# A change to a kernel

A Trainium2 kernel in raw Bass. Each change is traced through the code before it is run; then its result is given, and at the end why.

## The inputs

From the reference program:

~~~python
kernel_name = 'mk_xattn_ffn_d1_seqx_r4_385b17'
~~~

The reference program's inputs, by name, type and shape:

~~~text
x: float32 [8, 256, 256]
ctx_1024: float32 [8, 256, 256]
L0_xattn_w_q: float32 [256, 256]
L0_xattn_w_k: float32 [256, 256]
L0_xattn_w_v: float32 [256, 256]
L0_ffn_base_W: float32 [256, 256]
L0_ffn_base_b: float32 [256]
L0_ffn_disc_mu: float32 [8, 256]
L0_ffn_disc_sigma: float32 [8, 256]
L0_ffn_down_W: float32 [8, 256, 64]
L0_ffn_down_b: float32 [8, 64]
L0_ffn_up_W: float32 [8, 64, 256]
L0_ffn_up_b: float32 [8, 256]
L0_ffn_conv_W: float32 [8, 256, 256]
L0_ffn_conv_b: float32 [8, 256]
~~~

## The kernel

This version passes the check below. Parts that the changes do not touch are left out, as marked.

~~~python
import numpy as np
import concourse.bass as bass
from concourse import mybir
from contextlib import ExitStack
def xattn_ffn_program(nc, x, xT, ctxT, wqT, wkT, wv, base_wT, mu_T, sigma_T,
                      down_w, down_bT, up_aug, conv_wT, conv_b, base_b, out):
    f32 = mybir.dt.float32
    f32r = mybir.dt.float32r
    bf16 = mybir.dt.bfloat16
    u32 = mybir.dt.uint32
    ALU = mybir.AluOpType
    ACT = mybir.ActivationFunctionType
    AX = mybir.AxisListType
    P = 128
    B, S, D = x.shape
    E, R = down_w.shape[0], down_w.shape[2]
    KD = D // P
    QT = S // P
    SC = P * (1 + 2)
    EPS = 1e-5
    MASKED = -1e30
    HI, LO = 0, 1
    WARM = 10
    ctx = ExitStack()
    with ctx:
        def sb(name, shape, dt=f32):
            return ctx.enter_context(nc.sbuf_tensor(name, shape, dt))
        def pb(name, shape=(P, 512)):
            return ctx.enter_context(nc.psum_tensor(name, list(shape), f32))
        def sem(name):
            return ctx.enter_context(nc.semaphore(name))
        x_sb = sb("x_sb", [P, B, QT, D])
        xT_sb = sb("xT_sb", [P, B, KD, S])
# ... lines 34 to 37 left out
        wb_sb = sb("wb_sb", [P, KD, D])
        mu_sb = sb("mu_sb", [P, KD, E])
        sg_sb = sb("sg_sb", [P, KD, E])
        dw_sb = sb("dw_sb", [P, E, KD, R])
        up_sb = sb("up_sb", [P, E, KD, P])
        cw_sb = sb("cw_sb", [P, E, KD, D])
        row_bias = sb("row_bias", [P, E, D])
        base_row = sb("base_row", [P, D])
        bd_aug = sb("bd_aug", [P, E])
# ... lines 47 to 50 left out
        ones_col = sb("ones_col", [P, 1])
# ... lines 52 to 56 left out
        wbs = [sb(f"wbs{h}", [P, KD, D], f32r) for h in (HI, LO)]
        dws = sb("dws", [P, E, 2, KD, R], f32r)
# ... lines 59 to 65 left out
        tab_c = sb("tab_c", [P, KD, E])
        loss_c = sb("loss_c", [1, E])
        xs = sb("xs", [P, 2, 2, KD, S], f32r)
# ... lines 69 to 93 left out
        best = sb("best", [1, B, 8])
        pick = sb("pick", [1, B, 8], u32)
        dsel = sb("dsel", [P, 2, KD, P], f32r)
        bsel = sb("bsel", [P, 1])
        h_f = sb("h_f", [P, S])
        hs = sb("hs", [P, 2, S], f32r)
        ps_t, ps_v, ps_s, ps_o, ps_z, ps_h = [pb(n) for n in ("ps_t", "ps_v", "ps_s", "ps_o", "ps_z", "ps_h")]
# ... lines 101 to 105 left out
        h_ps = ps_h[:, 0:S]
        l_ps = ps_h[0:1, S:S + E]
        y_ps = [t[:, :].rearrange("p (t d) -> p t d", t=QT) for t in ps_y]
        fold_bank = [ps_h, ps_y[1], ps_y[0]]
        FB = len(fold_bank)
        wq_in, wk_in, wv_in, wb_in = sem("wq_in"), sem("wk_in"), sem("wv_in"), sem("wb_in")
        disc_in, down_in, bias_in = sem("disc_in"), sem("down_in"), sem("bias_in")
# ... lines 113 to 118 left out
        names = ("warm_ok id0 id_ok idh0 idh_ok mask0 mask_ok pow_ok ones_ok dpad_ok upad_ok bd0 bd_ok bias0 bias_ok "
                 "wq_summed wq_meaned wqc_ok mc_ready mc_hi mc_lo wv_hi wv_lo wb_hi wb_lo dw_hi dw_lo "
                 "sg2_ok iv_ok muiv_ok tab_ok lossc_ready lossc_ok u_ready u_sum u_hi u_lo "
                 "x_hi x_lo c_hi c_lo t_ready t_hi t_lo v_ready v_hi v_lo st1_ok mom1_ok var1_ok rs1_ok "
                 "s_ready max_ok nmax_ok exp_ok pt_ready pt_hi pt_lo o_ready rinv_ok x2_ok st2_ok mom2_ok "
                 "var2_ok negm_ok rs2_ok nm2_ok z_ok z_ready z_hi z_sq z_lo l_ready nloss_ok best_ok pick_ok dsel_ok bsel_ok "
                 "h_ready relu_ok h_hi h_lo base_ready y_ready fin_ok").split()
        q = {n: sem(n) for n in names}
        def raw(ap):
            return ap.bitcast(f32)
        block = ctx.enter_context(nc.Block())
        @block.sync
        def _(sp):
            def weights(dst, src, done):
                sp.dma_start(dst[:, :, :], src.rearrange("(k p) n -> p k n", p=P)).then_inc(done, 16)
            def transposed(dst, src, b, done):
                sp.dma_start(dst[:, b, :, :], src[b].rearrange("(k p) s -> p k s", p=P)).then_inc(done[b], 16)
            def natural(b):
                sp.dma_start(x_sb[:, b, :, :], x[b].rearrange("(t p) d -> p t d", p=P)).then_inc(x_in[b], 16)
            def batch(b):
                transposed(xT_sb, xT, b, xT_in)
                transposed(cT_sb, ctxT, b, cT_in)
                natural(b)
            def fold_weights(j):
                es = slice(4 * j, 4 * j + 4)
                sp.dma_start(up_sb[:, es, :, 0:R + 1],
                             up_aug[es].rearrange("e (k p) r -> p e k r", p=P)).then_inc(up_in[j], 16)
                for i in (2 * j, 2 * j + 1):
                    sp.dma_start(cw_sb[:, 2 * i:2 * i + 2, :, :],
                                 conv_wT[2 * i:2 * i + 2].rearrange("e (k p) o -> p e k o", p=P)).then_inc(conv_in[i], 16)
            weights(wqT_sb, wqT, wq_in)
            weights(wkT_sb, wkT, wk_in)
            transposed(cT_sb, ctxT, 0, cT_in)
            weights(wv_sb, wv, wv_in)
            transposed(xT_sb, xT, 0, xT_in)
            transposed(cT_sb, ctxT, 1, cT_in)
            natural(0)
            transposed(xT_sb, xT, 1, xT_in)
            natural(1)
            sp.wait_ge(q["upad_ok"], 1)
            fold_weights(0)
            sp.wait_ge(q["bias0"], 1)
            sp.dma_start(row_bias[R:R + 1, :, :], conv_b.rearrange("(a e) d -> a e d", a=1)).then_inc(bias_in, 16)
            sp.dma_start(base_row[R:R + 1, :], base_b.rearrange("(a d) -> a d", a=1)).then_inc(bias_in, 16)
            batch(2)
            fold_weights(1)
            weights(wb_sb, base_wT, wb_in)
            sp.dma_start(mu_sb[:, :, :], mu_T.rearrange("(k p) e -> p k e", p=P)).then_inc(disc_in, 16)
            sp.dma_start(sg_sb[:, :, :], sigma_T.rearrange("(k p) e -> p k e", p=P)).then_inc(disc_in, 16)
            sp.dma_start(dw_sb[:, :, :, :], down_w.rearrange("e (k p) r -> p e k r", p=P)).then_inc(down_in, 16)
            sp.wait_ge(q["bd0"], 2)
            sp.dma_start(bd_aug[0:R, :], down_bT).then_inc(q["bd_ok"], 16)
            for b in range(3, B):
                batch(b)
            for b in range(B):
                sp.wait_ge(q["fin_ok"], b + 1)
                sp.dma_start(out[b].rearrange("(t p) d -> p t d", p=P), x2[:, b, :, :]).then_inc(stored, 16)
            sp.wait_ge(stored, 16 * B)
        @block.gpsimd
        def _(pool):
            g = nc.gpsimd
            def sub_lo(lo, src, hi, done):
                g.tensor_tensor(lo, src, raw(hi), ALU.subtract).then_inc(done, 1)
            def x_lo(b):
                pool.wait_ge(q["x_hi"], b + 1)
                sub_lo(xs[:, b % 2, LO, :, :], xT_sb[:, b, :, :], xs[:, b % 2, HI, :, :], q["x_lo"])
            def c_lo(b):
                pool.wait_ge(q["c_hi"], b + 1)
                sub_lo(cs[:, b % 2, LO, :, :], cT_sb[:, b, :, :], cs[:, b % 2, HI, :, :], q["c_lo"])
            def rstd1(b):
                pool.wait_ge(q["mom1_ok"], QT * (b + 2))
                if b >= 2:
                    pool.wait_ge(q["rs1_ok"], b // 2)
                g.tensor_scalar(var1[:, :], mom1[:, b:b + 2, :, 1], float(D), EPS * D, ALU.mult, ALU.add).then_inc(q["var1_ok"], 1)
                pool.wait_ge(q["var1_ok"], b // 2 + 1)
                g.tensor_tensor(rs1[:, b:b + 2, :], var1[:, :], half_neg[:, :], ALU.pow).then_inc(q["rs1_ok"], 1)
            def rstd2(b):
                pool.wait_ge(q["mom2_ok"], QT * (b + 1))
                if b >= 1:
                    pool.wait_ge(q["rs2_ok"], b)
                    pool.wait_ge(q["nm2_ok"], b)
                g.tensor_scalar(var2[:, :], mom2[:, b, :, 1], 1.0, EPS, ALU.mult, ALU.add).then_inc(q["var2_ok"], 1)
                g.tensor_scalar(negm[:, :], mom2[:, b, :, 0], -1.0, 0.0, ALU.mult, ALU.add).then_inc(q["negm_ok"], 1)
                pool.wait_ge(q["var2_ok"], b + 1)
                g.tensor_tensor(rs2[:, b, :], var2[:, :], half_neg[:, 0:QT], ALU.pow).then_inc(q["rs2_ok"], 1)
                pool.wait_ge(q["rs2_ok"], b + 1)
                pool.wait_ge(q["negm_ok"], b + 1)
                g.tensor_tensor(nm2[:, b, :], negm[:, :], rs2[:, b, :], ALU.mult).then_inc(q["nm2_ok"], 1)
            def normalize(b):
                pool.wait_ge(q["nm2_ok"], b + 1)
                pool.wait_ge(q["x2_ok"], QT * (b + 1))
                if b >= 1:
                    pool.wait_ge(q["z_ready"], b)
                for t in range(QT):
                    g.tensor_scalar(z[:, t, :], x2[:, b, t, :], rs2[:, b, t:t + 1], nm2[:, b, t:t + 1],
                                    ALU.mult, ALU.add).then_inc(q["z_ok"], 1)
            def select_down(b):
                pool.wait_ge(q["pick_ok"], b + 1)
                e = pool.value_load(pick[0:1, b, 0:1], min_val=0, max_val=E - 1)
                if b == 0:
                    pool.wait_ge(q["dw_lo"], 1)
                    pool.wait_ge(q["bd_ok"], 16)
                    pool.wait_ge(q["dpad_ok"], 1)
                else:
                    pool.wait_ge(q["h_ready"], b)
                    pool.wait_ge(q["h_hi"], b)
                g.tensor_copy(dsel[:, :, :, 0:R], raw(dws[:, bass.ds(e, 1), :, :, :])).then_inc(q["dsel_ok"], 1)
                g.tensor_copy(bsel[:, :], bd_aug[:, bass.ds(e, 1)]).then_inc(q["bsel_ok"], 1)
            def h_lo(b):
                pool.wait_ge(q["relu_ok"], b + 1)
                pool.wait_ge(q["h_hi"], b + 1)
                sub_lo(hs[:, LO, :], h_f[:, :], hs[:, HI, :], q["h_lo"])
            g.memset(half_neg[:, :], -0.5).then_inc(q["pow_ok"], 1)
            pool.wait_ge(q["pow_ok"], 1)
            g.memset(up_sb[:, :, :, R + 1:P], 0.0).then_inc(q["upad_ok"], 1)
            x_lo(0)
            g.memset(row_bias[:, :, :], 0.0).then_inc(q["bias0"], 1)
            g.memset(ident_h[:, :], 0.0).then_inc(q["idh0"], 1)
            g.memset(mask_h[:, :], 0.0).then_inc(q["mask0"], 1)
            g.memset(ident[:, :], 0.0).then_inc(q["id0"], 1)
# ... lines 239 to 244 left out
            pool.wait_ge(q["id0"], 1)
            g.affine_select(out=ident[:, :], in_=ident[:, :], compare_op=ALU.not_equal, fill=1.0, base=0,
                            pattern=[[-1, P]], channel_multiplier=1).then_inc(q["id_ok"], 1)
            x_lo(1)
            rstd1(0)
            g.memset(bd_aug[:, :], 0.0).then_inc(q["bd0"], 1)
            pool.wait_ge(q["bd0"], 1)
            g.memset(bd_aug[R:R + 1, :], 1.0).then_inc(q["bd0"], 1)
            pool.wait_ge(q["bd0"], 2)
            g.memset(raw(dsel[:, :, :, :]), 0.0).then_inc(q["dpad_ok"], 1)
            for i in range(0, B + 2):
                if 1 <= i <= B:
                    rstd2(i - 1)
                    normalize(i - 1)
                if i >= 2:
                    select_down(i - 2)
                if i + 2 < B:
                    x_lo(i + 2)
                if i >= 2:
                    h_lo(i - 2)
                if i == 1:
                    pool.wait_ge(q["wb_hi"], 1)
                    sub_lo(wbs[LO][:, :, :], wb_sb[:, :, :], wbs[HI][:, :, :], q["wb_lo"])
                if i + 2 < B:
                    c_lo(i + 2)
                    if i % 2 == 1:
                        rstd1(i + 1)
        @block.scalar
        def _(act):
            a = nc.scalar
            def copy_hi(hi, src, done):
                a.activation(hi, src, ACT.Copy).then_inc(done, 1)
            def x_hi(b):
                act.wait_ge(xT_in[b], 16)
                if b >= 2:
                    act.wait_ge(q["t_ready"], b - 1)
                copy_hi(xs[:, b % 2, HI, :, :], xT_sb[:, b, :, :], q["x_hi"])
            def c_hi(b):
                act.wait_ge(cT_in[b], 16)
                if b >= 2:
                    act.wait_ge(q["s_ready"], b - 1)
                copy_hi(cs[:, b % 2, HI, :, :], cT_sb[:, b, :, :], q["c_hi"])
            def t_hi(b):
                act.wait_ge(q["t_ready"], b + 1)
                copy_hi(ts[:, HI, :, :], t_ps, q["t_hi"])
            def v_hi(b):
                act.wait_ge(q["v_ready"], b + 1)
                if b >= 2:
                    act.wait_ge(q["o_ready"], b - 1)
                copy_hi(vs[:, b % 2, HI, :, :], v_ps, q["v_hi"])
            def exps(b):
                act.wait_ge(q["nmax_ok"], b + 1)
                if b >= 1:
                    act.wait_ge(q["pt_ready"], b)
                a.activation(prob[:, 0:P], ps_s[:, 0:P], ACT.Exp, bias=nmax[:, b, 0:1], scale=rs1[:, b, 0:1],
                             accum_out=rsum[:, b, 0:1]).then_inc(q["exp_ok"], 1)
                a.activation(prob[:, P:SC], ps_s[:, P:SC], ACT.Exp, bias=nmax[:, b, 1:2], scale=rs1[:, b, 1:2],
                             accum_out=rsum[:, b, 1:2]).then_inc(q["exp_ok"], 1)
            def pt_hi(b):
                act.wait_ge(q["pt_ready"], b + 1)
                if b >= 1:
                    act.wait_ge(q["o_ready"], b)
                copy_hi(pts[:, HI, :], ps_s[:, 0:SC], q["pt_hi"])
            def relu(b):
                act.wait_ge(q["h_ready"], b + 1)
                act.wait_ge(q["bsel_ok"], b + 1)
                if b >= 1:
                    act.wait_ge(q["h_lo"], b)
                a.activation(h_f[:, :], h_ps, ACT.Relu, bias=bsel[:, 0:1]).then_inc(q["relu_ok"], 1)
                if b >= 1:
                    act.wait_ge(q["y_ready"], b)
                a.activation(hs[:, HI, :], h_ps, ACT.Relu, bias=bsel[:, 0:1]).then_inc(q["h_hi"], 1)
            def z_hi(b):
                act.wait_ge(q["z_ready"], b + 1)
                if b >= 2:
                    act.wait_ge(q["h_ready"], b - 1)
                for k in range(KD):
                    a.activation(zs[:, b % 2, HI, k, :], z_ps[:, k, :], ACT.Copy,
                                 accum_out=pooled[:, b, k:k + 1]).then_inc(q["z_hi"], 1)
                for k in range(KD):
                    if b + k >= 1:
                        act.wait_ge(q["z_sq"], KD * b + k)
                    a.activation(sq[:, :], z_ps[:, k, :], ACT.Square,
                                 accum_out=pooled[:, b, KD + k:KD + k + 1]).then_inc(q["z_sq"], 1)
            def u_hi(j):
                act.wait_ge(q["u_sum"], j + 1)
                copy_hi(us[:, 2 * j:2 * j + 2, HI, :], u_f[:, j % 2, :, :], q["u_hi"])
            c_hi(0)
            act.wait_ge(wv_in, 16)
            copy_hi(wvs[HI][:, :, :], wv_sb[:, :, :], q["wv_hi"])
            x_hi(0)
            act.wait_ge(q["mc_ready"], 1)
            copy_hi(mc[HI][:, :, :], t_ps, q["mc_hi"])
            c_hi(1)
            v_hi(0)
            x_hi(1)
            t_hi(0)
            v_hi(1)
            for i in range(0, B + 2):
                if i + 2 < B:
                    x_hi(i + 2)
                    c_hi(i + 2)
                if i < B:
                    exps(i)
                if i + 1 < B:
                    t_hi(i + 1)
                if i == 0:
                    u_hi(0)
                if i < B:
                    pt_hi(i)
                if i >= 2:
                    relu(i - 2)
                if i == 0:
                    u_hi(1)
                    u_hi(2)
                if i == 1:
                    u_hi(3)
                    act.wait_ge(wb_in, 16)
                    copy_hi(wbs[HI][:, :, :], wb_sb[:, :, :], q["wb_hi"])
                if 1 <= i <= B:
                    z_hi(i - 1)
                if i == 1:
                    act.wait_ge(down_in, 16)
                    copy_hi(dws[:, :, HI, :, :], dw_sb[:, :, :, :], q["dw_hi"])
                if 1 <= i and i + 1 < B:
                    v_hi(i + 1)
        @block.vector
        def _(dve):
            v = nc.vector
            def sub_lo(lo, src, hi, done):
                v.tensor_tensor(lo, src, raw(hi), ALU.subtract).then_inc(done, 1)
            def moments(src, stats, mom, b, st_ok, mom_ok):
                for t in range(QT):
                    v.bn_stats(stats[:, b % 2, t, :], src[:, b, t, :]).then_inc(st_ok, 1)
                for t in range(QT):
                    dve.wait_ge(st_ok, QT * b + t + 1)
                    v.bn_aggr(mom[:, b, t, :], stats[:, b % 2, t, :]).then_inc(mom_ok, 1)
            def moments1(b):
                dve.wait_ge(x_in[b], 16)
                if b >= 2:
                    dve.wait_ge(q["mom1_ok"], QT * (b - 1))
                moments(x_sb, stats1, mom1, b, q["st1_ok"], q["mom1_ok"])
            def argmin(b):
                dve.wait_ge(q["l_ready"], b + 1)
                v.tensor_tensor(nloss[:, b, :], l_ps, loss_c[:, :], ALU.add).then_inc(q["nloss_ok"], 1)
                dve.wait_ge(q["nloss_ok"], b + 1)
                v.max(best[:, b, :], nloss[:, b, :]).then_inc(q["best_ok"], 1)
                dve.wait_ge(q["best_ok"], b + 1)
                v.max_index(pick[:, b, :], best[:, b, :], nloss[:, b, :]).then_inc(q["pick_ok"], 1)
            def row_max(b):
                dve.wait_ge(q["s_ready"], b + 1)
                v.reduce_max(rmax[:, b, 0:1], ps_s[:, 0:P], AX.X).then_inc(q["max_ok"], 1)
                v.reduce_max(rmax[:, b, 1:2], ps_s[:, P:SC], AX.X).then_inc(q["max_ok"], 1)
                dve.wait_ge(q["max_ok"], QT * (b + 1))
                dve.wait_ge(q["rs1_ok"], b // 2 + 1)
                v.scalar_tensor_tensor(out=nmax[:, b, :], in0=rmax[:, b, :], scalar=-1.0, in1=rs1[:, b, :],
                                       op0=ALU.mult, op1=ALU.mult).then_inc(q["nmax_ok"], 1)
            def t_lo(b):
                dve.wait_ge(q["t_hi"], b + 1)
                sub_lo(ts[:, LO, :, :], t_ps, ts[:, HI, :, :], q["t_lo"])
            def v_lo(b):
                dve.wait_ge(q["v_hi"], b + 1)
                sub_lo(vs[:, b % 2, LO, :, :], v_ps, vs[:, b % 2, HI, :, :], q["v_lo"])
            def pt_lo(b):
                dve.wait_ge(q["pt_hi"], b + 1)
                sub_lo(pts[:, LO, :], ps_s[:, 0:SC], pts[:, HI, :], q["pt_lo"])
            def z_lo(b):
                dve.wait_ge(q["z_sq"], KD * (b + 1))
                sub_lo(zs[:, b % 2, LO, :, :], z_ps, zs[:, b % 2, HI, :, :], q["z_lo"])
            def residual(b):
                dve.wait_ge(q["exp_ok"], QT * (b + 1))
                v.reciprocal(rinv[:, b, :], rsum[:, b, :]).then_inc(q["rinv_ok"], 1)
                dve.wait_ge(q["rinv_ok"], b + 1)
                dve.wait_ge(q["o_ready"], b + 1)
                for t in range(QT):
                    v.scalar_tensor_tensor(out=x2[:, b, t, :], in0=o_ps[:, t, :], scalar=rinv[:, b, t:t + 1],
                                           in1=x_sb[:, b, t, :], op0=ALU.mult, op1=ALU.add).then_inc(q["x2_ok"], 1)
            def moments2(b):
                dve.wait_ge(q["x2_ok"], QT * (b + 1))
                if b >= 2:
                    dve.wait_ge(q["mom2_ok"], QT * (b - 1))
                moments(x2, stats2, mom2, b, q["st2_ok"], q["mom2_ok"])
            def finish(b):
                dve.wait_ge(q["y_ready"], b + 1)
                dve.wait_ge(q["z_ok"], QT * (b + 1))
                v.tensor_tensor(x2[:, b, :, :], y_ps[b % 2], x2[:, b, :, :], ALU.add).then_inc(q["fin_ok"], 1)
            def fold_sum(j):
                dve.wait_ge(q["u_ready"], j + 1)
                if j >= 2:
                    dve.wait_ge(q["u_lo"], j - 1)
                bank = fold_bank[j % FB][:, :].rearrange("p (e d) -> p e d", e=2)
                v.tensor_tensor(u_f[:, j % 2, :, :], bank, row_bias[:, 2 * j:2 * j + 2, :], ALU.add).then_inc(q["u_sum"], 1)
            def fold_lo(j):
                dve.wait_ge(q["u_hi"], j + 1)
                sub_lo(us[:, 2 * j:2 * j + 2, LO, :], u_f[:, j % 2, :, :], us[:, 2 * j:2 * j + 2, HI, :], q["u_lo"])
            def bias_row():
                dve.wait_ge(bias_in, 32)
                v.tensor_tensor(row_bias[R:R + 1, :, :], row_bias[R:R + 1, :, :],
                                base_row[R:R + 1, :].rearrange("p (a d) -> p a d", a=1).broadcast_to((1, E, D)),
                                ALU.add).then_inc(q["bias_ok"], 1)
                dve.wait_ge(q["bias_ok"], 1)
            def discriminator():
                dve.wait_ge(disc_in, 32)
                v.tensor_tensor(sg2[:, :, :], sg_sb[:, :, :], sg_sb[:, :, :], ALU.mult).then_inc(q["sg2_ok"], 1)
                dve.wait_ge(q["sg2_ok"], 1)
                v.reciprocal(inv_var[:, :, :], sg2[:, :, :]).then_inc(q["iv_ok"], 1)
                dve.wait_ge(q["iv_ok"], 1)
                v.tensor_tensor(mu_iv[:, :, :], mu_sb[:, :, :], inv_var[:, :, :], ALU.mult).then_inc(q["muiv_ok"], 1)
                dve.wait_ge(q["muiv_ok"], 1)
                v.tensor_scalar(tab_m2[:, :, :], inv_var[:, :, :], -1.0 / S, None, ALU.mult).then_inc(q["tab_ok"], 1)
                v.tensor_scalar(tab_m1[:, :, :], mu_iv[:, :, :], 2.0 / S, None, ALU.mult).then_inc(q["tab_ok"], 1)
                v.scalar_tensor_tensor(out=tab_c[:, :, :], in0=mu_iv[:, :, :], scalar=-1.0, in1=mu_sb[:, :, :],
                                       op0=ALU.mult, op1=ALU.mult).then_inc(q["tab_ok"], 1)
            v.memset(ones_col[:, :], 1.0).then_inc(q["ones_ok"], 1)
            v.memset(warm[:, :], 0.0).then_inc(q["warm_ok"], 1)
            dve.wait_ge(wq_in, 16)
# ... lines 461 to 464 left out
            for k in range(KD):
                v.tensor_scalar(wqc[:, k, :], wqT_sb[:, k, :], wq_sum[:, k:k + 1], None,
                                ALU.subtract).then_inc(q["wqc_ok"], 1)
            def c_lo(b):
                dve.wait_ge(q["c_hi"], b + 1)
                sub_lo(cs[:, b % 2, LO, :, :], cT_sb[:, b, :, :], cs[:, b % 2, HI, :, :], q["c_lo"])
            c_lo(0)
            dve.wait_ge(q["wv_hi"], 1)
            sub_lo(wvs[LO][:, :, :], wv_sb[:, :, :], wvs[HI][:, :, :], q["wv_lo"])
            dve.wait_ge(q["mc_hi"], 1)
            sub_lo(mc[LO][:, :, :], t_ps, mc[HI][:, :, :], q["mc_lo"])
            moments1(0)
            c_lo(1)
            v_lo(0)
            t_lo(0)
            moments1(1)
            v_lo(1)
            for i in range(0, B + 2):
                if i >= 2:
                    argmin(i - 2)
                if i < B:
                    row_max(i)
                if i == 0:
                    bias_row()
                if i + 1 < B:
                    t_lo(i + 1)
                if i == 0:
                    fold_sum(0)
                if i < B:
                    pt_lo(i)
                if i == 0:
                    fold_lo(0)
                    fold_sum(1)
                    fold_lo(1)
                if i + 2 < B:
                    moments1(i + 2)
                if i == 1:
                    fold_sum(3)
                    discriminator()
                if 1 <= i <= B:
                    z_lo(i - 1)
                if i == 1:
                    dve.wait_ge(q["lossc_ready"], 1)
                    v.tensor_copy(loss_c[:, :], l_ps).then_inc(q["lossc_ok"], 1)
                    dve.wait_ge(q["lossc_ok"], 1)
                if i < B:
                    residual(i)
                    moments2(i)
                if i == 0:
                    fold_sum(2)
                    fold_lo(2)
                if 1 <= i and i + 1 < B:
                    v_lo(i + 1)
                if i == 1:
                    fold_lo(3)
                    dve.wait_ge(q["dw_hi"], 1)
                    sub_lo(dws[:, :, LO, :, :], dw_sb[:, :, :, :], dws[:, :, HI, :, :], q["dw_lo"])
                if i >= 2:
                    finish(i - 2)
        @block.tensor
        def _(pe):
            t = nc.tensor
            def mm(dst, lhsT, rhs, start, stop):
                return t.matmul(dst, lhsT, rhs, start=start, stop=stop, skip_group_check=True)
            def mm_split(dst, lhs, rhs, start, stop):
                mm(dst, lhs[LO], rhs[HI], start, False)
                mm(dst, lhs[HI], rhs[LO], False, False)
                return mm(dst, lhs[HI], rhs[HI], False, stop)
            def halves(tile, *at):
                return [tile[(slice(None),) + at[:-1] + (h,) + tuple(at[-1])] for h in (HI, LO)]
            def project_t(b):
                pe.wait_ge(q["x_lo"], b + 1)
                if b == 0:
                    pe.wait_ge(q["mc_lo"], 1)
                else:
                    pe.wait_ge(q["t_lo"], b)
                for m in range(KD):
                    for k in range(KD):
                        last = mm_split(t_ps[:, m, :], [mc[h][:, k, m * P:(m + 1) * P] for h in (HI, LO)],
                                        [xs[:, b % 2, h, k, :] for h in (HI, LO)], k == 0, k == KD - 1)
                last.then_inc(q["t_ready"], 1)
            def project_v(b):
                pe.wait_ge(q["c_lo"], b + 1)
                if b == 0:
                    pe.wait_ge(q["wv_lo"], 1)
                else:
                    pe.wait_ge(q["v_lo"], b)
                for m in range(QT):
                    for k in range(KD):
                        last = mm_split(v_ps[:, m, :], [cs[:, b % 2, h, k, m * P:(m + 1) * P] for h in (HI, LO)],
                                        [wvs[h][:, k, :] for h in (HI, LO)], k == 0, k == KD - 1)
                last.then_inc(q["v_ready"], 1)
# ... lines 557 to 573 left out
            def transpose_p(b):
                pe.wait_ge(q["exp_ok"], QT * (b + 1))
                if b == 0:
                    pe.wait_ge(q["id_ok"], 1)
                for j in range(SC // P):
                    last = t.transpose(ps_s[:, j * P:(j + 1) * P], prob[:, j * P:(j + 1) * P], ident[:, :])
                last.then_inc(q["pt_ready"], 1)
            def attend(b):
                pe.wait_ge(q["pt_lo"], b + 1)
                pe.wait_ge(q["v_lo"], b + 1)
                if b >= 1:
                    pe.wait_ge(q["x2_ok"], QT * b)
                for m, j, k, first, stop in ((0, 0, 0, True, True), (1, 1, 0, True, False), (1, 2, 1, False, True)):
                    last = mm_split(o_ps[:, m, :], [pts[:, h, j * P:(j + 1) * P] for h in (HI, LO)],
                                    [vs[:, b % 2, h, k, :] for h in (HI, LO)], first, stop)
                last.then_inc(q["o_ready"], 1)
            def transpose_z(b):
                pe.wait_ge(q["z_ok"], QT * (b + 1))
                if b >= 1:
                    pe.wait_ge(q["z_lo"], b)
                for k in range(KD):
                    for m in range(QT):
                        last = t.transpose(z_ps[:, k, m * P:(m + 1) * P], z[:, m, k * P:(k + 1) * P], ident[:, :])
                last.then_inc(q["z_ready"], 1)
            def base(b):
                pe.wait_ge(q["z_lo"], b + 1)
                if b == 0:
                    pe.wait_ge(q["wb_lo"], 1)
                    pe.wait_ge(q["u_sum"], E // 2)
                if b >= 2:
                    pe.wait_ge(q["fin_ok"], b - 1)
                for m in range(QT):
                    for k in range(KD):
                        mm_split(y_ps[b % 2][:, m, :],
                                 [zs[:, b % 2, h, k, m * P:(m + 1) * P] for h in (HI, LO)],
                                 [wbs[h][:, k, :] for h in (HI, LO)], m == 0 and k == 0, False)
            def losses(b):
                pe.wait_ge(q["z_sq"], KD * (b + 1))
                if b == 0:
                    pe.wait_ge(q["lossc_ok"], 1)
                else:
                    pe.wait_ge(q["h_hi"], b)
                    pe.wait_ge(q["nloss_ok"], b)
                tabs = [tab_m1, tab_m2]
                for j in range(2 * KD):
                    last = mm(l_ps, pooled[:, b, j:j + 1], tabs[j // KD][:, j % KD, :], j == 0, j == 2 * KD - 1)
                last.then_inc(q["l_ready"], 1)
            def down(b):
                pe.wait_ge(q["dsel_ok"], b + 1)
                pe.wait_ge(q["nloss_ok"], b + 1)
                for k in range(KD):
                    last = mm_split(h_ps, [dsel[:, h, k, :] for h in (HI, LO)],
                                    [zs[:, b % 2, h, k, :] for h in (HI, LO)], k == 0, k == KD - 1)
                last.then_inc(q["h_ready"], 1)
            def chosen(b):
                pe.wait_ge(q["pick_ok"], b + 1)
                return pe.value_load(pick[0:1, b, 0:1], min_val=0, max_val=E - 1)
            def expert(b, e):
                pe.wait_ge(q["h_lo"], b + 1)
                if b == 0:
                    pe.wait_ge(q["u_lo"], E // 2)
                for m in range(QT):
                    last = mm_split(y_ps[b % 2][:, m, :], [hs[:, h, m * P:(m + 1) * P] for h in (HI, LO)],
                                    [us[:, bass.ds(e, 1), h, :] for h in (HI, LO)], False, m == QT - 1)
                last.then_inc(q["y_ready"], 1)
            def fold(j):
                pe.wait_ge(up_in[j // 2], 16)
                pe.wait_ge(conv_in[j], 16)
                if j >= FB:
                    pe.wait_ge(q["u_sum"], j - FB + 1)
                bank = fold_bank[j % FB]
                for s, e in enumerate((2 * j, 2 * j + 1)):
                    for k in range(KD):
                        last = mm(bank[:, s * D:(s + 1) * D], up_sb[:, e, k, :], cw_sb[:, e, k, :],
                                  k == 0, k == KD - 1)
                last.then_inc(q["u_ready"], 1)
            pe.wait_ge(q["warm_ok"], 1)
            for _ in range(WARM):
                mm(ps_y[1][:, :], warm[:, 0:P], warm[:, :], True, True)
            pe.wait_ge(wk_in, 16)
            pe.wait_ge(q["wqc_ok"], KD)
            for m in range(KD):
                for k in range(KD):
                    last = mm(t_ps[:, m, :], wqc[:, k, m * P:(m + 1) * P], wkT_sb[:, k, :], k == 0, k == KD - 1)
            last.then_inc(q["mc_ready"], 1)
            project_v(0)
            project_t(0)
            project_v(1)
            for i in range(0, B + 2):
                if i < B:
                    scores(i)
                if i + 1 < B:
                    project_t(i + 1)
                if i == 0:
                    fold(0)
                if i == 1:
                    fold(3)
                if 1 <= i <= B:
                    transpose_z(i - 1)
                if i < B:
                    transpose_p(i)
                if i == 0:
                    fold(1)
                if i >= 2:
                    down(i - 2)
                if 1 <= i and i + 1 < B:
                    project_v(i + 1)
                if i >= 2:
                    e = chosen(i - 2)
                if i < B:
                    attend(i)
                if i == 0:
                    fold(2)
                if i >= 2:
                    expert(i - 2, e)
                if i == 1:
                    pe.wait_ge(q["tab_ok"], 3)
                    pe.wait_ge(q["ones_ok"], 1)
                    pe.wait_ge(q["u_sum"], E // 2)
                    for k in range(KD):
                        last = mm(l_ps, ones_col[:, :], tab_c[:, k, :], k == 0, k == KD - 1)
                    last.then_inc(q["lossc_ready"], 1)
                if 1 <= i <= B:
                    base(i - 1)
                    losses(i - 1)
_INS = ["x", "xT", "ctxT", "wqT", "wkT", "wv", "base_wT", "mu_T", "sigma_T",
        "down_w", "down_bT", "up_aug", "conv_wT", "conv_b", "base_b"]
def kernel(**inputs):
    import numpy as _np
    import concourse.bacc as _bacc
    from concourse import mybir as _mybir
    from concourse.bass_utils import run_bass_kernel_spmd as _run
    a = {n: _np.asarray(v) for n, v in inputs.items()}
    laid = {
        "x": a["x"],
        "xT": a["x"].transpose(0, 2, 1),
        "ctxT": a["ctx_1024"].transpose(0, 2, 1),
        "wqT": a["L0_xattn_w_q"].T,
        "wkT": a["L0_xattn_w_k"].T,
        "wv": a["L0_xattn_w_v"],
        "base_wT": a["L0_ffn_base_W"].T,
        "mu_T": a["L0_ffn_disc_mu"].T,
        "sigma_T": a["L0_ffn_disc_sigma"].T,
        "down_w": a["L0_ffn_down_W"],
        "down_bT": a["L0_ffn_down_b"].T,
        "up_aug": _np.concatenate([a["L0_ffn_up_W"].transpose(0, 2, 1), a["L0_ffn_up_b"][:, :, None]], axis=2),
        "conv_wT": a["L0_ffn_conv_W"].transpose(0, 2, 1),
        "conv_b": a["L0_ffn_conv_b"],
        "base_b": a["L0_ffn_base_b"],
    }
    nc = _bacc.Bacc("TRN2", target_bir_lowering=False, num_devices=1)
    arrays, args = {}, []
    for name in _INS:
        arr = _np.ascontiguousarray(laid[name])
        arrays[f"in_{name}"] = arr
        args.append(nc.dram_tensor(f"in_{name}", arr.shape, _mybir.dt.from_np(arr.dtype), kind="ExternalInput").ap())
    out = nc.dram_tensor("out_0", a["x"].shape, _mybir.dt.from_np(a["x"].dtype), kind="ExternalOutput").ap()
    xattn_ffn_program(nc, *args, out)
    r = _run(nc, [arrays], core_ids=[0])
    return r.results[0]["out_0"]
~~~

## The check

Each version is built for the chip and then run in the instruction-level simulator with its race detector on. The run must end, and the outputs must be finite and agree with the reference within bounds. A version can fail by a data race, a semaphore race, a deadlock, NaN or inf, wrong values, a read of memory that it has not written, or a refusal by the build. The simulator fills memory that was never written with NaN and refuses most reads of bytes that still belong to an earlier tile.

## Change 1, to the kernel above

~~~diff
--- before.py
+++ after.py
@@ -94,7 +94,6 @@
         best = sb("best", [1, B, 8])
         pick = sb("pick", [1, B, 8], u32)
         dsel = sb("dsel", [P, 2, KD, P], f32r)
-        bsel = sb("bsel", [P, 1])
         h_f = sb("h_f", [P, S])
         hs = sb("hs", [P, 2, S], f32r)
         ps_t, ps_v, ps_s, ps_o, ps_z, ps_h = [pb(n) for n in ("ps_t", "ps_v", "ps_s", "ps_o", "ps_z", "ps_h")]
@@ -121,7 +120,7 @@
                  "sg2_ok iv_ok muiv_ok tab_ok lossc_ready lossc_ok u_ready u_sum u_hi u_lo "
                  "x_hi x_lo c_hi c_lo t_ready t_hi t_lo v_ready v_hi v_lo st1_ok mom1_ok var1_ok rs1_ok "
                  "s_ready max_ok nmax_ok exp_ok pt_ready pt_hi pt_lo o_ready rinv_ok x2_ok st2_ok mom2_ok "
-                 "var2_ok negm_ok rs2_ok nm2_ok z_ok z_ready z_hi z_sq z_lo l_ready nloss_ok best_ok pick_ok dsel_ok bsel_ok "
+                 "var2_ok negm_ok rs2_ok nm2_ok z_ok z_ready z_hi z_sq z_lo l_ready nloss_ok best_ok pick_ok dsel_ok "
                  "h_ready relu_ok h_hi h_lo base_ready y_ready fin_ok").split()
         q = {n: sem(n) for n in names}
         def raw(ap):
@@ -157,14 +156,9 @@
             natural(1)
             sp.wait_ge(q["upad_ok"], 1)
             fold_weights(0)
-            sp.wait_ge(q["bias0"], 1)
-            sp.dma_start(row_bias[R:R + 1, :, :], conv_b.rearrange("(a e) d -> a e d", a=1)).then_inc(bias_in, 16)
-            sp.dma_start(base_row[R:R + 1, :], base_b.rearrange("(a d) -> a d", a=1)).then_inc(bias_in, 16)
+            weights(wb_sb, base_wT, wb_in)
             batch(2)
             fold_weights(1)
-            weights(wb_sb, base_wT, wb_in)
-            sp.dma_start(mu_sb[:, :, :], mu_T.rearrange("(k p) e -> p k e", p=P)).then_inc(disc_in, 16)
-            sp.dma_start(sg_sb[:, :, :], sigma_T.rearrange("(k p) e -> p k e", p=P)).then_inc(disc_in, 16)
             sp.dma_start(dw_sb[:, :, :, :], down_w.rearrange("e (k p) r -> p e k r", p=P)).then_inc(down_in, 16)
             sp.wait_ge(q["bd0"], 2)
             sp.dma_start(bd_aug[0:R, :], down_bT).then_inc(q["bd_ok"], 16)
@@ -212,27 +206,13 @@
                 for t in range(QT):
                     g.tensor_scalar(z[:, t, :], x2[:, b, t, :], rs2[:, b, t:t + 1], nm2[:, b, t:t + 1],
                                     ALU.mult, ALU.add).then_inc(q["z_ok"], 1)
-            def select_down(b):
-                pool.wait_ge(q["pick_ok"], b + 1)
-                e = pool.value_load(pick[0:1, b, 0:1], min_val=0, max_val=E - 1)
-                if b == 0:
-                    pool.wait_ge(q["dw_lo"], 1)
-                    pool.wait_ge(q["bd_ok"], 16)
-                    pool.wait_ge(q["dpad_ok"], 1)
-                else:
-                    pool.wait_ge(q["h_ready"], b)
-                    pool.wait_ge(q["h_hi"], b)
-                g.tensor_copy(dsel[:, :, :, 0:R], raw(dws[:, bass.ds(e, 1), :, :, :])).then_inc(q["dsel_ok"], 1)
-                g.tensor_copy(bsel[:, :], bd_aug[:, bass.ds(e, 1)]).then_inc(q["bsel_ok"], 1)
             def h_lo(b):
                 pool.wait_ge(q["relu_ok"], b + 1)
                 pool.wait_ge(q["h_hi"], b + 1)
                 sub_lo(hs[:, LO, :], h_f[:, :], hs[:, HI, :], q["h_lo"])
+            g.memset(row_bias[:, :, :], 0.0).then_inc(q["bias0"], 1)
             g.memset(half_neg[:, :], -0.5).then_inc(q["pow_ok"], 1)
-            pool.wait_ge(q["pow_ok"], 1)
             g.memset(up_sb[:, :, :, R + 1:P], 0.0).then_inc(q["upad_ok"], 1)
-            x_lo(0)
-            g.memset(row_bias[:, :, :], 0.0).then_inc(q["bias0"], 1)
             g.memset(ident_h[:, :], 0.0).then_inc(q["idh0"], 1)
             g.memset(mask_h[:, :], 0.0).then_inc(q["mask0"], 1)
             g.memset(ident[:, :], 0.0).then_inc(q["id0"], 1)
@@ -245,28 +225,35 @@
             pool.wait_ge(q["id0"], 1)
             g.affine_select(out=ident[:, :], in_=ident[:, :], compare_op=ALU.not_equal, fill=1.0, base=0,
                             pattern=[[-1, P]], channel_multiplier=1).then_inc(q["id_ok"], 1)
-            x_lo(1)
-            rstd1(0)
             g.memset(bd_aug[:, :], 0.0).then_inc(q["bd0"], 1)
             pool.wait_ge(q["bd0"], 1)
             g.memset(bd_aug[R:R + 1, :], 1.0).then_inc(q["bd0"], 1)
             pool.wait_ge(q["bd0"], 2)
             g.memset(raw(dsel[:, :, :, :]), 0.0).then_inc(q["dpad_ok"], 1)
+            pool.wait_ge(q["dpad_ok"], 1)
+            pool.wait_ge(bias_in, 32)
+            g.tensor_tensor(row_bias[R:R + 1, :, :], row_bias[R:R + 1, :, :],
+                            base_row[R:R + 1, :].rearrange("p (a d) -> p a d", a=1).broadcast_to((1, E, D)),
+                            ALU.add).then_inc(q["bias_ok"], 1)
+            pool.wait_ge(q["bias_ok"], 1)
+            x_lo(1)
+            rstd1(0)
             for i in range(0, B + 2):
                 if 1 <= i <= B:
                     rstd2(i - 1)
                     normalize(i - 1)
-                if i >= 2:
-                    select_down(i - 2)
                 if i + 2 < B:
                     x_lo(i + 2)
                 if i >= 2:
                     h_lo(i - 2)
-                if i == 1:
+                if i + 2 < B:
+                    c_lo(i + 2)
+                if i == 0:
                     pool.wait_ge(q["wb_hi"], 1)
                     sub_lo(wbs[LO][:, :, :], wb_sb[:, :, :], wbs[HI][:, :, :], q["wb_lo"])
+                    pool.wait_ge(q["dw_hi"], 1)
+                    sub_lo(dws[:, :, LO, :, :], dw_sb[:, :, :, :], dws[:, :, HI, :, :], q["dw_lo"])
                 if i + 2 < B:
-                    c_lo(i + 2)
                     if i % 2 == 1:
                         rstd1(i + 1)
         @block.scalar
@@ -305,15 +292,25 @@
                 if b >= 1:
                     act.wait_ge(q["o_ready"], b)
                 copy_hi(pts[:, HI, :], ps_s[:, 0:SC], q["pt_hi"])
-            def relu(b):
+            def select_down(b):
+                act.wait_ge(q["pick_ok"], b + 1)
+                e = act.value_load(pick[0:1, b, 0:1], min_val=0, max_val=E - 1)
+                if b == 0:
+                    act.wait_ge(q["dw_lo"], 1)
+                    act.wait_ge(q["bd_ok"], 16)
+                    act.wait_ge(q["dpad_ok"], 1)
+                else:
+                    act.wait_ge(q["h_ready"], b)
+                a.activation(dsel[:, :, :, 0:R], raw(dws[:, bass.ds(e, 1), :, :, :]), ACT.Copy).then_inc(q["dsel_ok"], 1)
+                return e
+            def relu(b, e):
                 act.wait_ge(q["h_ready"], b + 1)
-                act.wait_ge(q["bsel_ok"], b + 1)
                 if b >= 1:
                     act.wait_ge(q["h_lo"], b)
-                a.activation(h_f[:, :], h_ps, ACT.Relu, bias=bsel[:, 0:1]).then_inc(q["relu_ok"], 1)
+                a.activation(h_f[:, :], h_ps, ACT.Relu, bias=bd_aug[:, bass.ds(e, 1)]).then_inc(q["relu_ok"], 1)
                 if b >= 1:
                     act.wait_ge(q["y_ready"], b)
-                a.activation(hs[:, HI, :], h_ps, ACT.Relu, bias=bsel[:, 0:1]).then_inc(q["h_hi"], 1)
+                a.activation(hs[:, HI, :], h_ps, ACT.Relu, bias=bd_aug[:, bass.ds(e, 1)]).then_inc(q["h_hi"], 1)
             def z_hi(b):
                 act.wait_ge(q["z_ready"], b + 1)
                 if b >= 2:
@@ -329,6 +326,11 @@
             def u_hi(j):
                 act.wait_ge(q["u_sum"], j + 1)
                 copy_hi(us[:, 2 * j:2 * j + 2, HI, :], u_f[:, j % 2, :, :], q["u_hi"])
+            act.dma_start(mu_sb[:, :, :], mu_T.rearrange("(k p) e -> p k e", p=P)).then_inc(disc_in, 16)
+            act.dma_start(sg_sb[:, :, :], sigma_T.rearrange("(k p) e -> p k e", p=P)).then_inc(disc_in, 16)
+            act.dma_start(base_row[R:R + 1, :], base_b.rearrange("(a d) -> a d", a=1)).then_inc(bias_in, 16)
+            act.wait_ge(q["bias0"], 1)
+            act.dma_start(row_bias[R:R + 1, :, :], conv_b.rearrange("(a e) d -> a e d", a=1)).then_inc(bias_in, 16)
             c_hi(0)
             act.wait_ge(wv_in, 16)
             copy_hi(wvs[HI][:, :, :], wv_sb[:, :, :], q["wv_hi"])
@@ -341,6 +343,8 @@
             t_hi(0)
             v_hi(1)
             for i in range(0, B + 2):
+                if i >= 2:
+                    e = select_down(i - 2)
                 if i + 2 < B:
                     x_hi(i + 2)
                     c_hi(i + 2)
@@ -348,26 +352,26 @@
                     exps(i)
                 if i + 1 < B:
                     t_hi(i + 1)
+                if i < B:
+                    pt_hi(i)
+                if i == B:
+                    relu(i - 2, e)
+                if 1 <= i <= B:
+                    z_hi(i - 1)
+                if i >= 2 and i != B:
+                    relu(i - 2, e)
+                if 1 <= i and i + 1 < B:
+                    v_hi(i + 1)
                 if i == 0:
                     u_hi(0)
-                if i < B:
-                    pt_hi(i)
-                if i >= 2:
-                    relu(i - 2)
-                if i == 0:
+                    act.wait_ge(wb_in, 16)
+                    copy_hi(wbs[HI][:, :, :], wb_sb[:, :, :], q["wb_hi"])
                     u_hi(1)
+                    act.wait_ge(down_in, 16)
+                    copy_hi(dws[:, :, HI, :, :], dw_sb[:, :, :, :], q["dw_hi"])
                     u_hi(2)
                 if i == 1:
                     u_hi(3)
-                    act.wait_ge(wb_in, 16)
-                    copy_hi(wbs[HI][:, :, :], wb_sb[:, :, :], q["wb_hi"])
-                if 1 <= i <= B:
-                    z_hi(i - 1)
-                if i == 1:
-                    act.wait_ge(down_in, 16)
-                    copy_hi(dws[:, :, HI, :, :], dw_sb[:, :, :, :], q["dw_hi"])
-                if 1 <= i and i + 1 < B:
-                    v_hi(i + 1)
         @block.vector
         def _(dve):
             v = nc.vector
@@ -437,12 +441,6 @@
             def fold_lo(j):
                 dve.wait_ge(q["u_hi"], j + 1)
                 sub_lo(us[:, 2 * j:2 * j + 2, LO, :], u_f[:, j % 2, :, :], us[:, 2 * j:2 * j + 2, HI, :], q["u_lo"])
-            def bias_row():
-                dve.wait_ge(bias_in, 32)
-                v.tensor_tensor(row_bias[R:R + 1, :, :], row_bias[R:R + 1, :, :],
-                                base_row[R:R + 1, :].rearrange("p (a d) -> p a d", a=1).broadcast_to((1, E, D)),
-                                ALU.add).then_inc(q["bias_ok"], 1)
-                dve.wait_ge(q["bias_ok"], 1)
             def discriminator():
                 dve.wait_ge(disc_in, 32)
                 v.tensor_tensor(sg2[:, :, :], sg_sb[:, :, :], sg_sb[:, :, :], ALU.mult).then_inc(q["sg2_ok"], 1)
@@ -471,56 +469,55 @@
             c_lo(0)
             dve.wait_ge(q["wv_hi"], 1)
             sub_lo(wvs[LO][:, :, :], wv_sb[:, :, :], wvs[HI][:, :, :], q["wv_lo"])
+            dve.wait_ge(q["x_hi"], 1)
+            sub_lo(xs[:, 0, LO, :, :], xT_sb[:, 0, :, :], xs[:, 0, HI, :, :], q["x_lo"])
+            discriminator()
             dve.wait_ge(q["mc_hi"], 1)
             sub_lo(mc[LO][:, :, :], t_ps, mc[HI][:, :, :], q["mc_lo"])
+            v_lo(0)
+            c_lo(1)
+            t_lo(0)
             moments1(0)
-            c_lo(1)
-            v_lo(0)
-            t_lo(0)
             moments1(1)
             v_lo(1)
+            dve.wait_ge(q["lossc_ready"], 1)
+            v.tensor_copy(loss_c[:, :], ps_o[0:1, 0:E]).then_inc(q["lossc_ok"], 1)
+            dve.wait_ge(q["lossc_ok"], 1)
             for i in range(0, B + 2):
-                if i >= 2:
-                    argmin(i - 2)
                 if i < B:
                     row_max(i)
-                if i == 0:
-                    bias_row()
+                if 3 <= i <= B:
+                    finish(i - 3)
                 if i + 1 < B:
                     t_lo(i + 1)
+                if i < B:
+                    pt_lo(i)
+                if i + 2 < B:
+                    moments1(i + 2)
                 if i == 0:
                     fold_sum(0)
-                if i < B:
-                    pt_lo(i)
-                if i == 0:
-                    fold_lo(0)
-                    fold_sum(1)
-                    fold_lo(1)
-                if i + 2 < B:
-                    moments1(i + 2)
-                if i == 1:
-                    fold_sum(3)
-                    discriminator()
+                if i == B:
+                    finish(B - 2)
                 if 1 <= i <= B:
                     z_lo(i - 1)
-                if i == 1:
-                    dve.wait_ge(q["lossc_ready"], 1)
-                    v.tensor_copy(loss_c[:, :], l_ps).then_inc(q["lossc_ok"], 1)
-                    dve.wait_ge(q["lossc_ok"], 1)
                 if i < B:
                     residual(i)
                     moments2(i)
                 if i == 0:
+                    fold_lo(0)
+                    fold_sum(1)
                     fold_sum(2)
+                    fold_lo(1)
                     fold_lo(2)
                 if 1 <= i and i + 1 < B:
                     v_lo(i + 1)
                 if i == 1:
+                    fold_sum(3)
+                if 1 <= i <= B:
+                    argmin(i - 1)
+                if i == 1:
                     fold_lo(3)
-                    dve.wait_ge(q["dw_hi"], 1)
-                    sub_lo(dws[:, :, LO, :, :], dw_sb[:, :, :, :], dws[:, :, HI, :, :], q["dw_lo"])
-                if i >= 2:
-                    finish(i - 2)
+            finish(B - 1)
         @block.tensor
         def _(pe):
             t = nc.tensor
@@ -610,10 +607,10 @@
             def losses(b):
                 pe.wait_ge(q["z_sq"], KD * (b + 1))
                 if b == 0:
-                    pe.wait_ge(q["lossc_ok"], 1)
+                    pe.wait_ge(q["u_sum"], E // 2)
                 else:
+                    pe.wait_ge(q["nloss_ok"], b)
                     pe.wait_ge(q["h_hi"], b)
-                    pe.wait_ge(q["nloss_ok"], b)
                 tabs = [tab_m1, tab_m2]
                 for j in range(2 * KD):
                     last = mm(l_ps, pooled[:, b, j:j + 1], tabs[j // KD][:, j % KD, :], j == 0, j == 2 * KD - 1)
@@ -636,17 +633,18 @@
                     last = mm_split(y_ps[b % 2][:, m, :], [hs[:, h, m * P:(m + 1) * P] for h in (HI, LO)],
                                     [us[:, bass.ds(e, 1), h, :] for h in (HI, LO)], False, m == QT - 1)
                 last.then_inc(q["y_ready"], 1)
-            def fold(j):
+            def fold(j, parts=(0, 1)):
                 pe.wait_ge(up_in[j // 2], 16)
                 pe.wait_ge(conv_in[j], 16)
                 if j >= FB:
                     pe.wait_ge(q["u_sum"], j - FB + 1)
                 bank = fold_bank[j % FB]
-                for s, e in enumerate((2 * j, 2 * j + 1)):
+                for s in parts:
                     for k in range(KD):
-                        last = mm(bank[:, s * D:(s + 1) * D], up_sb[:, e, k, :], cw_sb[:, e, k, :],
+                        last = mm(bank[:, s * D:(s + 1) * D], up_sb[:, 2 * j + s, k, :], cw_sb[:, 2 * j + s, k, :],
                                   k == 0, k == KD - 1)
-                last.then_inc(q["u_ready"], 1)
+                if s == 1:
+                    last.then_inc(q["u_ready"], 1)
             pe.wait_ge(q["warm_ok"], 1)
             for _ in range(WARM):
                 mm(ps_y[1][:, :], warm[:, 0:P], warm[:, :], True, True)
@@ -657,6 +655,11 @@
                     last = mm(t_ps[:, m, :], wqc[:, k, m * P:(m + 1) * P], wkT_sb[:, k, :], k == 0, k == KD - 1)
             last.then_inc(q["mc_ready"], 1)
             project_v(0)
+            pe.wait_ge(q["tab_ok"], 3)
+            pe.wait_ge(q["ones_ok"], 1)
+            for k in range(KD):
+                last = mm(ps_o[0:1, 0:E], ones_col[:, :], tab_c[:, k, :], k == 0, k == KD - 1)
+            last.then_inc(q["lossc_ready"], 1)
             project_t(0)
             project_v(1)
             for i in range(0, B + 2):
@@ -665,37 +668,36 @@
                 if i + 1 < B:
                     project_t(i + 1)
                 if i == 0:
-                    fold(0)
-                if i == 1:
-                    fold(3)
-                if 1 <= i <= B:
+                    fold(0, (0,))
+                if 1 <= i < B:
                     transpose_z(i - 1)
                 if i < B:
                     transpose_p(i)
                 if i == 0:
-                    fold(1)
+                    fold(0, (1,))
                 if i >= 2:
                     down(i - 2)
                 if 1 <= i and i + 1 < B:
                     project_v(i + 1)
-                if i >= 2:
-                    e = chosen(i - 2)
+                if i == 1:
+                    fold(3)
                 if i < B:
                     attend(i)
+                if i >= B:
+                    expert(i - 2, chosen(i - 2))
+                if i == B:
+                    transpose_z(i - 1)
+                if 1 <= i < B:
+                    base(i - 1)
+                if 1 <= i <= B:
+                    losses(i - 1)
+                if i == B:
+                    base(i - 1)
+                if 2 <= i < B:
+                    expert(i - 2, chosen(i - 2))
                 if i == 0:
+                    fold(1)
                     fold(2)
-                if i >= 2:
-                    expert(i - 2, e)
-                if i == 1:
-                    pe.wait_ge(q["tab_ok"], 3)
-                    pe.wait_ge(q["ones_ok"], 1)
-                    pe.wait_ge(q["u_sum"], E // 2)
-                    for k in range(KD):
-                        last = mm(l_ps, ones_col[:, :], tab_c[:, k, :], k == 0, k == KD - 1)
-                    last.then_inc(q["lossc_ready"], 1)
-                if 1 <= i <= B:
-                    base(i - 1)
-                    losses(i - 1)
 _INS = ["x", "xT", "ctxT", "wqT", "wkT", "wv", "base_wT", "mu_T", "sigma_T",
         "down_w", "down_bT", "up_aug", "conv_wT", "conv_b", "base_b"]
 def kernel(**inputs):
~~~

### Trace

1. Hunks in order.
 - `bsel` and `bsel_ok` are removed.
 - SP: the bias, `mu` and `sg` loads leave; `wb` moves ahead of `batch(2)`.
 - Pool: `select_down` leaves. `x_lo(0)` and the `pow_ok` wait leave. The `row_bias` memset becomes first, the bias add arrives, and `x_lo(1)`, `rstd1(0)` follow it. `wb_lo` and `dw_lo` run at i=0.
 - ScalarE: `select_down` arrives, and `relu` takes its bias from `bd_aug[:, bass.ds(e, 1)]`. Four DMAs arrive at the start; `wb_hi`, `dw_hi` move to i=0.
 - VectorE: `bias_row` leaves. `x_lo(0)` arrives, incrementing `x_lo`. The discriminator and `loss_c` come before the loop; argmin and finish are shifted.
 - PE: the loss constant goes to `ps_o[0:1, 0:E]`. Fold 0 is split; base, losses, expert and `transpose_z` are reordered.

 The loops imply E=8 (folds 0..3). B is taken as 4 for the hand run.

2. Who now orders the `row_bias` add against its reader? Pool memset gives `bias0`; ScalarE waits on it and issues the row load. Pool waits `bias_in` 32, the total of both loads, then adds and waits `bias_ok`. Only afterwards does Pool run `rstd1(0)`, which gives `rs1_ok`. VectorE's `row_max(0)` holds `dve.wait_ge(q["rs1_ok"], b // 2 + 1)` ahead of `fold_sum(0)`. The read is ordered.

3. Does `half_neg` lose its guard with the `pow_ok` wait? Pool later waits `bd0` and `dpad_ok`, set by later Pool instructions. Per the Trainium skill's GPSIMD page, an instruction completes when all eight cores are done. Each core serves its own queue in order, so a later completion covers the memset. `rstd1(0)` comes after these waits.

4. The loss constant in `ps_o`. The PE waits `tab_ok` 3 and `ones_ok`, and gives `lossc_ready`. VectorE copies before its loop and waits `lossc_ok`. `attend(0)` writes `o_ps` after `pt_lo` 1, which VectorE raises later. `ps_h` is no longer touched by the constant, and `losses(0)` waits `u_sum` 4, after `fold_sum(3)` has read that bank.

5. Startup for a cycle. VectorE: `c_lo(0)`, `wv_lo`, `x_lo(0)`, discriminator, `mc_lo`. The discriminator needs only `disc_in` 32 from ScalarE's first DMAs. PE: `project_v(0)`, constant, `project_t(0)`, `project_v(1)`. ScalarE: `v_hi(0)`, `x_hi(1)`, `t_hi(0)`, `v_hi(1)`. Each wait names something earlier on another queue; no cycle here.

6. Trip i=0. PE runs fold 0, `attend(0)`, fold 1, fold 2. VectorE runs `residual(0)`, `fold_lo(0)`, `fold_sum(1)`, `fold_sum(2)` with `u_lo` 1, then `fold_lo(1)`. ScalarE: `u_hi(0)`, `wb_hi`, `u_hi(1)`, `dw_hi`, `u_hi(2)`. Pool waits `wb_hi`, then `dw_hi`. Reuse of `u_f[0]` by fold 2 follows `fold_lo(0)`. It moves forward.

7. Trips 1 and 2. `base(0)` waits `u_sum` 4 from `fold_sum(3)`, after `v_lo(2)`; `v_hi(2)` needs `project_v(2)`, earlier on the PE. `argmin(0)` gives `pick_ok` 1, and `select_down(0)` opens ScalarE's i=2. `down(0)` needs `dsel_ok` 1; `losses(1)` needs `h_hi` 1 from `relu(0)`, which needs only `h_ready` 1. `expert(0)` needs `h_lo` 1 and `u_lo` 4. All reachable.

8. Trips 4 and 5. `relu(2)` precedes `z_hi(3)`; `expert(2)` needs `h_lo` 3, after `normalize(3)` on Pool. `finish(2)` waits `y_ready` 3, then `z_lo(3)`. `transpose_z(3)` follows `expert(2)`, then `losses(3)` and `base(3)` with `fin_ok` 2. Trip 5 is `select_down(3)`, `down(3)`, `relu(3)`, `h_lo(3)`, `expert(3)`; `finish(3)` follows VectorE's loop. No cycle in the printed lines; `scores` is partly left out.

9. Rewrites of `dsel` and `h_ps`. `select_down(b)` waits `h_ready` b, so the previous `down` has read `dsel`. `losses(b)` waits `h_hi` b, so `relu` has left the bank. `down` waits `nloss_ok` b+1. `bd_aug` is covered by `bd_ok` 16, which SP issues after `bd0` 2. `dws` is covered by `dw_lo`. The Trainium skill allows a per-partition pointer bias on ScalarE; it does not say whether its address may come from a register, so some build doubt remains there.

10. Semaphore `x_lo` has changed hands: VectorE raises it for batch 0, Pool for batch 1 onward. The waiter is `pe.wait_ge(q["x_lo"], b + 1)`; in `project_t(0)` the value is 1. Can Pool's increment arrive first? Pool's `x_lo(1)` waits `dpad_ok`, `bias_in`, `bias_ok` and `x_hi` 2. `x_hi(1)` on ScalarE follows `v_hi(0)`, which waits `v_ready` 1. `project_v(0)` waits `c_lo` 1 and `wv_lo` 1. Both belong to VectorE instructions in front of the `x_lo(0)` subtract; neither waits for it. `mc_ready` rests on `wqc_ok`, earlier still.

11. Is there another edge? `t_hi(0)` would supply one, through `t_ready`, but it is queued after `x_hi(1)`. The PE's wait for `tab_ok` 3 comes after `v_ready` is raised. So the two increments are unordered, and the wait for 1 can be met by Pool's.

12. Do the data suffer? The next wait is `mc_lo` 1, a later VectorE instruction on a strict FIFO, so batch 0's low half is written before the matmul. The values stay right, yet the wait on `x_lo` itself is ambiguous. Contrast `c_lo`, also split: Pool's `c_lo(2)` needs `c_hi` 3, which needs `s_ready` 1, after the PE has passed its wait for `c_lo` 2. That split is ordered; this one is not.

13. Weighing. Data order, banks and progress hold where printed. The ambiguity of `x_lo` at value 1 exists by the dependency graph whatever the timing. The register-held bias is a lesser doubt. The forecast is that the detector reports a semaphore race on `x_lo`, with a pass possible if it credits the later `mc_lo` wait.

Verdict before the run: it fails with a semaphore race (chance of passing: 35 in 100).

### Result

The version passed the check.

## Why change 1 passed

A near version failed with a data race:

~~~text
PsumBankConflict: PSUM bank conflict (core 0): PE WRITE(ps_h) and the earlier Activation READ(ps_h) both use PSUM bank 5, partitions 0-31, and nothing orders them: the earlier instruction is Activation instruction #49 and engine PE is only synchronized with Activation instructions through #47.
Prior Instruction I-448 : ACT Activation out=[dt.float32r@hs_set:[[512, 128], [1, 256]]] in=[dt.float32@ps_h_set:[[512, 128], [1, 256]], dt.float32@bd_aug_set:R[Activation_tmp_445][[8, 128], [1, 1]], 1, 0] func=ActivationFunctionType.Relu  update:S[h_hi]++1
[cut]
~~~

From that version to this one:

~~~diff
--- before.py
+++ after.py
@@ -487,5 +487,5 @@
                 if i < B:
                     row_max(i)
-                if i >= 3:
+                if 3 <= i <= B:
                     finish(i - 3)
                 if i + 1 < B:
@@ -611,6 +611,5 @@
                 else:
                     pe.wait_ge(q["nloss_ok"], b)
-                if b >= 2:
-                    pe.wait_ge(q["h_hi"], b - 1)
+                    pe.wait_ge(q["h_hi"], b)
                 tabs = [tab_m1, tab_m2]
                 for j in range(2 * KD):
~~~

The place most easily broken is bank `ps_h`, which holds both `h_ps` and `l_ps`. In trip i the PE runs `losses(i - 1)` while ScalarE runs `relu(i - 2, e)`, now placed after `z_hi(i - 1)` for every i from 2 to B-1. So `pe.wait_ge(q["z_sq"], KD * (b + 1))` no longer covers the two relu reads, and `nloss_ok` counts VectorE work. Only `pe.wait_ge(q["h_hi"], b)` does: `relu(b - 1, e)` raises `h_hi` to b on its second read. It does not hang: `relu(0)` asks only for `h_ready` 1 beyond `e`, and a later `relu(b, e)` adds `h_lo` b and `y_ready` b, which the trip before raises.

The near version waited `b - 1`, and only for `b >= 2`. The other hunk, on `finish`, does not touch `ps_h`; it keeps `finish(B - 2)` from running a second time in trip B+1. Its message names the relu that updates `h_hi` as I-448 and Activation #49, with the PE synchronized through #47. That fits a wait ending at the last square, two relus short. The PE writer's id is cut, but it is `losses`: the repair changes no other line of the PE, and `down(b)` is covered through `dsel_ok`, issued on ScalarE after the previous relu. The rule, from the message and the Trainium skill's PSUM page: a PE write and a ScalarE read of one bank and quadrant need ordering, though the columns differ.

The `x_lo` wait also holds: the PE passes `tab_ok` 3 first, which VectorE raises after `x_lo(0)`.

On a chip. No chip run of this version is shown, and a pass in the simulator leaves that open.

The trace in hindsight. Step 11 went wrong. It weighed "The PE's wait for `tab_ok` 3 comes after `v_ready` is raised" only as an edge between the two increments, and assumed that unordered increments alone make a semaphore race. What it left out is what is certain when the waiter arrives. VectorE runs the `x_lo` subtract, then `discriminator()`, whose three last instructions raise `tab_ok`. The PE runs `pe.wait_ge(q["tab_ok"], 3)` before `project_t(0)`, so VectorE's `x_lo` increment precedes the wait for 1 on every schedule, and Pool's cannot stand in for it. `project_t(1)` asks for 2 and needs both.

Step 12 is therefore false in "the wait on `x_lo` itself is ambiguous" and in "this one is not"; it cleared `c_lo` by looking at the waiter, since Pool's increment there comes only after the wait is passed. Step 13 repeats the error in "The ambiguity of `x_lo` at value 1 exists by the dependency graph". The finding of steps 10 and 11 that the increments are unordered stands. Step 9 rightly closed the bank with `h_hi` b. Its build doubt about the register-held bias is settled by the pass, and the near message prints that operand. The trace established no fault in the passing version.

To carry over. When one semaphore gets increments from two engines, check whether each increment that a wait does not count is ordered after that wait or after the increments it counts, and whether every increment the wait needs is already ordered before it through other semaphores. When work sharing a PSUM bank is reordered, recount which wait covers the other engine's last read.
